# A change to a kernel

A Trainium2 kernel in raw Bass. Each change is traced through the code before it is run; then its result is given, and at the end why.

## The inputs

The reference program's inputs, by name, type and shape:

~~~text
x: float32 [1250, 768]
src: int32 [41250]
dst: int32 [41250]
edge_type_34: int32 [41250]
L0_gnn_norm_g: float32 [768]
L0_gnn_norm_b: float32 [768]
L0_gnn_W1: float32 [768, 768]
L0_gnn_a_src1: float32 [4, 192]
L0_gnn_a_dst1: float32 [4, 192]
L0_gnn_b1: float32 [768]
L0_gnn_W2: float32 [768, 192]
L0_gnn_a_src2: float32 [2, 96]
L0_gnn_a_dst2: float32 [2, 96]
L0_gnn_b2: float32 [192]
L0_gnn_Wu: float32 [960, 768]
L0_gnn_bu: float32 [768]
L1_gnn_W_rel: float32 [34, 768, 768]
L1_gnn_W_root: float32 [768, 768]
L1_gnn_b_rgcn: float32 [768]
L1_gnn_W_gcn: float32 [768, 768]
L1_gnn_b_gcn: float32 [768]
~~~

## The kernel

This version passes the check below. Parts that the changes do not touch are left out, as marked.

~~~python
from contextlib import ExitStack
import concourse.bass as bass
from concourse import mybir
ALU = mybir.AluOpType
ACT = mybir.ActivationFunctionType
AX = mybir.AxisListType
F32, F32R, F16, BF16, I32 = (mybir.dt.float32, mybir.dt.float32r, mybir.dt.float16,
                             mybir.dt.bfloat16, mybir.dt.int32)
ABSMAX = bass.bass_isa.ReduceOp.absmax
P = 128
def cdiv(a, b):
    return -(-a // b)
def program(nc, x, src, dst, etype, norm_g, norm_b, W1, a_src1, a_dst1, b1, W2, a_src2, a_dst2, b2,
            Wu, bu, W_rel, W_root, b_rgcn, W_gcn, b_gcn, out):
    N, D = x.shape
    E = src.shape[0]
    R = W_rel.shape[0]
# ... lines 18 to 20 left out
    NT = cdiv(N, P)
    KT = D // P
    LAST = N - (NT - 1) * P
    EPS, SLOPE, BIG = 1e-5, 0.2, 1e30
    XBITS = 10
    XSCALE = float(1 << XBITS)
    def rows(n):
        return LAST if n == NT - 1 else P
# ... lines 29 to 31 left out
    UE = UT * P
    UNITS = (E + NT * UE) // UE
    ET = UNITS * UT
    CW = N + R
    BANK = 512
    CBANKS = [(a, min(a + BANK, CW)) for a in range(0, CW, BANK)]
    NBANKS = [(a, min(a + BANK, N)) for a in range(0, N, BANK)]
# ... lines 39 to 41 left out
    with ctx:
        def sb(name, shape, dt):
            return ctx.enter_context(nc.sbuf_tensor(name, shape, dt))
        def sem(name):
            return ctx.enter_context(nc.semaphore(name))
        bank = [ctx.enter_context(nc.psum_tensor(f"bank{i}", [P, BANK], F32)) for i in range(8)]
        A0 = 0
        B0 = A0 + NT * CW * 4
        H0 = B0 + NT * N * 4
        M0 = H0 + NT * H1 * (C1 + 1) * 4
        V0 = M0 + NT * N * 2
# ... lines 53 to 68 left out
        ident = sb("ident", [P, P], F32)
        ones = sb("ones", [P, P], F32)
        tri = sb("tri", [P, P], F32)
        iota = sb("iota", [P, N], F16)
# ... lines 73 to 79 left out
        unit_bucket = sb("unit_bucket", [P, UNITS], I32)
# ... lines 81 to 88 left out
        mx = sb("mx", [P, NT, H1], F32)
        zz = sb("zz", [P, NT, H1], F32)
        lmax = sb("lmax", [P, NT, H1], F32)
# ... lines 92 to 99 left out
        rel_inv = src_s[:, 0:NT * R].rearrange("p (b r) -> p b r", r=R)
# ... lines 101 to 112 left out
        y_dram = [nc.dram_tensor(f"y_half{q}", (R * N, CH), F32, kind="Internal").ap() for q in range(HALVES)]
        w_dram = nc.dram_tensor("rel_inv_dram", (NT * P * R, 1), F32, kind="Internal").ap()
        credit_dram = nc.dram_tensor("credit_dram", (4, 16), F32, kind="Internal").ap()
        x1_dram = nc.dram_tensor("x1_dram", (N, D), F32, kind="Internal").ap()
# ... lines 117 to 130 left out
        bu_f, bt_f = (view(ia[0] + 4 * k, [n]) for k, n in ((0, UNITS), (UNITS, ET)))
        assert ia[0] + 4 * (UNITS + ET) <= B0
# ... lines 133 to 135 left out
        TILE = 5000
        wkA = A0 + NT * D * 4
        ring = [view(wkA + TILE * i, [N]) for i in range(4)]
# ... lines 139 to 141 left out
        xnT = view(B0, [KT, N])
        cT = view(B0, [NT, N])
        xs = view(H0, [NT, D])
        h1a = view(H0, [NT, H1, C1 + 1])
        o1T = view(H0, [KT, N])
# ... lines 147 to 149 left out
        mask = view(M0, [NT, N], BF16)
# ... lines 151 to 156 left out
        oh_d = view(B0 + KT * N * 4, [DU * UT, P], F16)
        assert UNITS % (2 * DU) == 0
# ... lines 159 to 161 left out
        bc1 = view(rowsV, [N])
        bcL = view(rowsV + TILE, [N])
        diag = view(rowsV + 2 * TILE, [NT, P])
        vecV = rowsV + 2 * TILE + NT * P * 4
        iota_i = view(V0, [N], I32)
# ... lines 167 to 170 left out
        o2T = view(V0 + 2 * D * 4, [H2, N], F32, C2)
# ... lines 172 to 177 left out
        XH = view(H0, [KT, N], F16)
        XL = view(H0 + KT * N * 2, [KT, N], F16)
        WB = KT * CH * 4
        w_raw = [view(A0 + i * WB, [KT, CH]) for i in range(2)]
        w_hi = [view(A0 + 2 * WB + i * WB, [KT, CH], F16) for i in range(2)]
        w_lo = [view(A0 + 2 * WB + i * WB + WB // 2, [KT, CH], F16) for i in range(2)]
        ybuf = [view(A0 + 4 * WB + i * CH * 4, [CH]) for i in range(4)]
        graw = [view(A0 + 4 * WB + (4 + i) * CH * 4, [CH]) for i in range(UT)]
        graw += [view(M0 + NT * D * 4 + i * CH * 4, [CH]) for i in range(UT)]
        hs = view(M0, [NT, D])
        hs_flat = view(M0, [NT * D])
        Wg = view(A0, [KT, D])
        HK = KT // HALVES
        uT = view(A0 + 2 * WB, [HK, N])
        share = view(H0, [NT, D])
        afterV = M0 + NT * D * 4
        ot = [view(afterV + i * D * 4, [D]) for i in range(2)]
        x1t = [view(afterV + (2 + i) * D * 4, [D]) for i in range(2)]
# ... lines 196 to 203 stand in the diff
        std_ready = sem("std_ready")
        var_ready = sem("var_ready")
        xn_ready = sem("xn_ready")
        w1a_ready = sem("w1a_ready")
        xnT_psum, xnT_ready = sem("xnT_psum"), sem("xnT_ready")
        s1_ready, s2_ready = sem("s1_ready"), sem("s2_ready")
        h_psum, h_ready = sem("h_psum"), sem("h_ready")
        part_tot, part_psum = sem("part_tot"), sem("part_psum")
        oh_lane, oh_ready, oh_fields, oh_types, oh_free = (sem(n) for n in (
            "oh_lane", "oh_ready", "oh_fields", "oh_types", "oh_free"))
        sort_psum, sorted_ready = sem("sort_psum"), sem("sorted_ready")
        units_ready = sem("units_ready")
        cnt_oh, cnt_diff, cnt_square, cnt_dst = (sem(n) for n in ("cnt_oh", "cnt_diff", "cnt_square", "cnt_dst"))
        cnt_psum, cnt_copied = sem("cnt_psum"), sem("cnt_copied")
        counts_ready, mask_ready, h_ones = sem("counts_ready"), sem("mask_ready"), sem("h_ones")
        rel_inv_ready, rel_inv_stored = sem("rel_inv_ready"), sem("rel_inv_stored")
        deg_summed, deg_ready, deg_sqrt = sem("deg_summed"), sem("deg_ready"), sem("deg_sqrt")
        cT_psum, cT_ready = sem("cT_psum"), sem("cT_ready")
        row_loaded = sem("row_loaded")
        a2_loaded, w2a_ready = sem("a2_loaded"), sem("w2a_ready")
        class Gat:
            def __init__(g, name, H, C, s, h, res, brow):
                g.H, g.C, g.s, g.h, g.res, g.brow = H, C, s, h, res, brow
                g.per = BANK // (C + 1)
# ... lines 228 to 233 stand in the diff
                return bank[b // g.per][0:r, at + lo:at + (g.C + 1 if hi is None else hi)]
        gat1 = Gat("gat1", H1, C1, s1, h1a, out1, row_a)
        gat2 = Gat("gat2", H2, C2, s2, h2, out2, b2row)
        o1T_psum, o1T_ready = sem("o1T_psum"), sem("o1T_ready")
        h2_psum, h2_ready = sem("h2_psum"), sem("h2_ready")
        o2T_psum, o2T_ready = sem("o2T_psum"), sem("o2T_ready")
        wu_loaded = sem("wu_loaded")
        xt_loaded = [sem(f"xt_loaded{i}") for i in range(XB)]
        xT_psum, xT_ready, y_psum, y_var, y_std, x1_ready = (sem(n) for n in (
            "xT_psum", "xT_ready", "y_psum", "y_var", "y_std", "x1_ready"))
        x1T_psum, x1_hi, x1_lo = (sem(n) for n in ("x1T_psum", "x1_hi", "x1_lo"))
        x1_stored = [sem("x1_stored0"), sem("x1_stored1")]
        w_loaded = [sem("w_loaded0"), sem("w_loaded1")]
# ... lines 247 to 278 left out
        PER = cdiv(UNITS, 2 * (PAIRS - 2))
        AGG_PAIRS = UNITS // (2 * PER)
        SPLIT_AT = [1, 4, 7][:PER]
        UNIT_AT = [4, 7, 10][:PER]
        assert R % 2 == 0 and UNITS == AGG_PAIRS * 2 * PER and UNITS % 2 == 0 and AGG_PAIRS <= PAIRS - 2
# ... lines 284 to 290 left out
        SUM_GROUPS = [(g, k) for g in range(len(NBANKS)) for k in range(HK)]
        UB = 3
        PIECES = []
        for j, (g, k) in enumerate(SUM_GROUPS):
            if NBANKS[g][1] - NBANKS[g][0] == BANK:
# ... lines 296 to 307 left out
        REST = UNITS - PARTS * PART
        assert REST == 2 * len(PIECES)
        CHAIN = 5
        assert UNITS % (2 * IDXB) == 0 and 2 * PER % IDXB == 0
# ... lines 312 to 315 left out
        def yslot(j, n):
            return (j * NT + n) % YB
        def yuse(q, i, j, n):
            return i * (2 * NT // YB) + (q * R * NT // YB + (j * NT + n) // YB)
        def unit(q, i, m, c):
            return i * m + (c + q * UNITS), c % 2, i * (m // 2) + (c // 2 + q * (UNITS // 2))
        class Count:
            def __init__(self, s):
                self.s, self.n = s, 0
            def add(self, ins, k=1):
                self.n += k
                ins.then_inc(self.s, k)
                return self.n
# ... lines 329 to 339 stand in the diff
            sp.dma_start(W2s[:, :, 0:D2], W2.rearrange("(k p) o -> p k o", p=P)).then_inc(w2_loaded, 16)
            for t, v in ((a_src2, a2s), (a_dst2, a2d)):
                sp.dma_start(v, t.rearrange("h c -> (h c)").partition_broadcast(P)).then_inc(a2_loaded, 16)
            sp.dma_start(b2row, b2.partition_broadcast(P)).then_inc(a2_loaded, 16)
            sp.wait_ge(rel_inv_ready, 1)
            sp.dma_start(w_dram.rearrange("(b p r) one -> p b (r one)", b=NT, p=P), rel_inv[:, :, :])\
                .then_inc(rel_inv_stored, 16)
            sp.wait_ge(gat1.out, H1 * gat1.banks)
            sp.dma_start(row_a[:, :], bu.partition_broadcast(P)).then_inc(row_loaded, 16)
            sp.wait_ge(gat2.max, NT * H2)
            sp.dma_start(Wux, Wu[0:D, :].rearrange("(k p) o -> p k o", p=P)).then_inc(wu_loaded, 16)
            sp.dma_start(Wuo, Wu[D:D + D2, :].rearrange("(k p) o -> p k o", p=C2)).then_inc(wu_loaded, 16)
            W_rel_v = W_rel.rearrange("r (k p) o -> p r k o", p=P)
# ... lines 353 to 361 left out
            sp.wait_ge(gat2.out, H2 * gat2.banks)
            for n in range(NT):
# ... lines 364 to 369 left out
                if n == XB - 1:
                    sp.wait_ge(o2T_ready, H2 * len(NBANKS))
# ... lines 372 to 381 left out
            for i in range(YB):
                sp.dma_start(credit_dram[i:i + 1, :], ones[0:1, 0:16]).then_inc(y_stored[i], 16)
            def store(q, i, j):
                for n in range(NT):
                    sp.wait_ge(r_copied, step(q, i, j) * NT + (n + 1 + RB))
                    sp.dma_start(y_dram[q][bass.ds((i * 2 + j) * N + n * P, rows(n)), :],
# ... lines 388 to 410 left out
        def _(pool):
            n = Count(pool_seq)
            nc.gpsimd.iota(iota_i, pattern=[[1, N]], base=0, channel_multiplier=0).then_inc(iota_ready, 1)
            nc.gpsimd.memset(ones[:, :], 1.0).then_inc(const_ready, 1)
# ... lines 415 to 418 left out
            n.add(nc.gpsimd.memset(ident[:, :], 0.0))
            n.add(nc.gpsimd.memset(tri[:, :], 1.0))
            pool.wait_ge(pool_seq, 2)
            nc.gpsimd.affine_select(out=ident[:, :], in_=ident[:, :], compare_op=ALU.not_equal, fill=1.0, base=0,
# ... lines 423 to 425 left out
            pool.wait_ge(xnT_psum, len(NBANKS) * KT)
            nc.gpsimd.memset(h1a[:, :, :, C1:C1 + 1], 1.0).then_inc(h_ones, 1)
            with pool.Fori(0, EC // NL) as i:
                for k in range(NL):
                    c = i * NL + k
                    pool.wait_ge(oh_lane, c + 1)
                    nc.gpsimd.tensor_tensor(oh_l[0:EP, k, 3, :], oh_l[0:EP, k, 0, :],
                                            typ_f[:, bass.ds(c, 1)].broadcast_to([EP, P]), ALU.mult).then_inc(oh_types, 1)
            pool.wait_ge(sorted_ready, 3)
            with pool.Fori(0, UNITS // DU) as i:
                for j in range(DU):
                    u = i * DU + j
                    pool.wait_ge(cnt_psum, u * len(CBANKS) + 1)
                    off = oh_d[:, j * UT:(j + 1) * UT, :]
                    nc.gpsimd.tensor_tensor(off, iota[:, 0:P].unsqueeze(1).broadcast_to([P, UT, P]),
                                            dst_s[:, bass.ds(u * UT, UT)].unsqueeze(2).broadcast_to([P, UT, P]),
# ... lines 442 to 449 stand in the diff
                pool.nop(nofuse=True)
                nc.gpsimd.partition_all_reduce(wgm[:, c], wabs[:, c], P, ABSMAX).then_inc(w_gmax, 1)
            def weigh(u):
                nc.gpsimd.tensor_copy(idx_now[:, 0, :], idx_w[:, bass.ds(u * UT, UT)]).then_inc(idx_copied, 1)
                pool.wait_ge(idx_copied, u + 1)
                pool.nop(nofuse=True)
                for t in range(UT):
                    nc.gpsimd.indirect_dma_start(
                        out=w_now[:, t:t + 1], out_offset=None, in_=w_dram,
                        in_offset=bass.IndirectOffsetOnAxis(ap=idx_now[:, 0, t:t + 1], axis=0)).then_inc(w_loaded_now[t], 16)
                for t in range(UT):
                    pool.wait_ge(w_loaded_now[t], (u + 1) * 16)
                nc.gpsimd.tensor_copy(w_s[:, bass.ds(u * UT, UT)], w_now[:, :]).then_inc(edge_w, 1)
# ... lines 463 to 465 left out
            def gather(q, i, m, c):
                V, place, _ = unit(q, i, m, c)
                pool.wait_ge(idx_copied, i * m + (c + UNITS + q * (UNITS + 1) + 1))
# ... lines 469 to 504 left out
            with pool.Fori(0, UNITS // (2 * IDXB)) as i:
# ... lines 506 to 516 left out
        def _(act):
            col = lambda v: v.rearrange("(k p) -> p k", p=P)
            with nc.allow_non_contiguous_dma(reason="short vectors, a few hundred elements"):
                act.dma_start(gcol[:, :], col(norm_g)).then_inc(vec_loaded, 16)
                act.dma_start(bcol[:, :], col(norm_b)).then_inc(vec_loaded, 16)
            act.dma_start(a1s, a_src1.rearrange("h c -> (h c)").partition_broadcast(P)).then_inc(vec_loaded, 16)
            act.dma_start(a1d, a_dst1.rearrange("h c -> (h c)").partition_broadcast(P)).then_inc(vec_loaded, 16)
# ... lines 524 to 526 left out
            act.wait_ge(vec_loaded, 64)
            for g in range(len(NBANKS)):
                a, b = NBANKS[g]
# ... lines 530 to 535 left out
            def h_copy(i):
# ... lines 537 to 539 left out
                if q == HALVES - 1:
                    nc.scalar.copy(s1[0:r, n, :], bank[H_BANK + i % HB][0:r, CH:CH + 2 * H1]).then_inc(s1_ready, 1)
                nc.scalar.copy(h1a[0:r, n, q * hh:(q + 1) * hh, 0:C1],
# ... lines 543 to 561 left out
            nc.scalar.copy(src_s[:, :], bank[0][:, 0:ET]).then_inc(sorted_ready, 1)
            nc.scalar.activation(dst_s[:, :], bank[1][:, 0:ET], ACT.Copy, bias=-1.0).then_inc(sorted_ready, 1)
            nc.scalar.copy(typ_s[:, :], bank[2][:, 0:ET]).then_inc(sorted_ready, 1)
            act.wait_ge(units_ready, 1)
            nc.scalar.copy(credit[:, 0:1], ones[:, 0:1]).then_inc(cnt_copied, len(CBANKS))
            def dst_onehot(i, c):
                act.wait_ge(cnt_square, i * DU + (c + 1))
                off = oh_d[:, c % DU * UT:(c % DU + 1) * UT, :]
                nc.scalar.activation(off, off, ACT.Relu, bias=ones[:, 0:1], scale=-1.0).then_inc(cnt_dst, 1)
            def count_copy(i, c):
                b = act.value_load(unit_bucket[0:1, bass.ds(i * DU + c, 1)], min_val=0, max_val=NT - 1)
                for j, (lo, hi) in enumerate(CBANKS):
                    act.wait_ge(cnt_psum, i * (DU * len(CBANKS)) + ((c + DU - 1) * len(CBANKS) + j + 2))
                    nc.scalar.copy(countsf[:, bass.ds(b * CW + lo, hi - lo)],
                                   bank[j][:, 0:hi - lo]).then_inc(cnt_copied, 1)
            dst_onehot(0, 0)
            dst_onehot(0, 1)
            with act.Fori(0, UNITS // DU - 1) as i:
                for c in range(DU):
                    count_copy(i, c)
                    dst_onehot(i, c + 2)
            count_copy(0, UNITS - DU)
# ... lines 584 to 601 stand in the diff
                def leaky(i):
                    h, c = divmod(i, NT)
                    r = rows(c)
                    if c == 0:
                        act.wait_ge(g.bc, g.H + 2 * h + 1)
                    if i >= 4:
                        act.wait_ge(g.pv, i - 3)
                    nc.scalar.activation(ring[i % 4][0:r, :], bc1[0:r, :], ACT.Identity,
                                         bias=mx[0:r, c, h:h + 1]).then_inc(g.lk, 1)
# ... lines 611 to 616 stand in the diff
                    if c + 1 < NT:
                        leaky(i + 1)
                    r = rows(c)
                    act.wait_ge(g.t, i + 1)
                    nc.scalar.activation(ring[i % 4][0:r, :], ring[i % 4][0:r, :], ACT.Exp).then_inc(g.ex, 1)
                    if h + 1 < g.H and c == NT - 2:
                        act.wait_ge(g.lk, NT * (h + 1))
                        row(g.H + 2 * h + 2, bc1)
                    if h + 1 < g.H and c == NT - 1:
                        leaky(i + 1)
                        act.wait_ge(g.t, NT * (h + 1))
                        row(g.H + 2 * h + 3, bcL)
            gat(gat1)
            for g, (a, b) in enumerate(NBANKS):
                for k in range(KT):
                    i = g * KT + k
                    act.wait_ge(o1T_psum, i + 1)
                    nc.scalar.copy(o1T[:, k, a:b], bank[i % 6][:, 0:b - a]).then_inc(o1T_ready, 1)
            for n in range(NT):
                r = rows(n)
                act.wait_ge(h2_psum, n + 1)
                nc.scalar.copy(s2[0:r, n, :], bank[n % 4][0:r, D2:D2 + 2 * H2]).then_inc(s2_ready, 1)
                nc.scalar.copy(h2[0:r, n, :, 0:C2],
                               bank[n % 4][0:r, 0:D2].rearrange("p (h c) -> p h c", h=H2)).then_inc(h2_ready, 1)
            gat(gat2)
            for j in range(H2):
                for g, (a, b) in enumerate(NBANKS):
                    i = j * len(NBANKS) + g
                    act.wait_ge(o2T_psum, i + 1)
                    nc.scalar.copy(o2T[:, j, a:b], bank[i][0:C2, 0:b - a]).then_inc(o2T_ready, 1)
# ... lines 647 to 659 left out
            def x_copy(n):
# ... lines 661 to 664 left out
                for j in range(2):
                    k0, k1 = (0, 4) if j == 0 else (4, KT)
                    ins = nc.scalar.copy(xT[n % 2][:, k0:k1, 0:r],
# ... lines 668 to 700 left out
            nc.scalar.copy(credit[:, 1:2], ones[:, 0:1]).then_inc(e_hi, 2 * UT)
            nc.scalar.copy(credit[:, 3:4], ones[:, 0:1]).then_inc(r_copied, RB)
            high(0, 0, 1)
            for q in range(HALVES):
                if q:
                    act.wait_ge(edge_w, UNITS)
# ... lines 707 to 719 left out
            def sums_out(q, j):
                g, k = SUM_GROUPS[j]
                a, b = NBANKS[g]
                act.wait_ge(uT_psum, q * len(SUM_GROUPS) + j + 1)
                nc.scalar.copy(uT[:, k, a:b], bank[j % UB][:, 0:b - a]).then_inc(uT_ready, 1)
# ... lines 725 to 745 left out
            piece_out(len(PIECES) - 1)
            for kind, j in FINAL:
                if kind == "sums":
                    sums_out(1, j)
                else:
                    act.wait_ge(o_var, j + 1)
                    nc.scalar.activation(sd[0:rows(j), j:j + 1], rstd[0:rows(j), j:j + 1], ACT.Sqrt).then_inc(o_std, 1)
        @block.vector
        def _(dve):
            seq = Count(dve_seq)
            def after(ins):
                dve.wait_ge(dve_seq, seq.add(ins))
            dve.wait_ge(iota_ready, 1)
# ... lines 759 to 767 stand in the diff
            dve.wait_ge(std_ready, 1)
            after(nc.vector.reciprocal(rstd[:, :], sd[:, :]))
            for n in range(NT):
                r = rows(n)
                nc.vector.tensor_scalar(xs[0:r, n, :], xs[0:r, n, :], mv[0:r, n, 0:1], rstd[0:r, n:n + 1],
                                        ALU.subtract, ALU.mult).then_inc(xn_ready, 1)
            dve.wait_ge(w1_loaded, 16)
            dve.wait_ge(vec_loaded, 64)
            for k in range(KT):
                for j, a in enumerate((a1s, a1d)):
                    after(nc.vector.tensor_tensor(prod, W1s[:, k, 0:D], a, ALU.mult))
                    ins = nc.vector.tensor_reduce(W1s[:, k, D + j * H1:D + (j + 1) * H1],
                                                  prod.rearrange("p (h c) -> p h c", h=H1), AX.X, ALU.add)
                    after(ins)
            nc.vector.memset(prod[:, 0:1], 0.0).then_inc(w1a_ready, 1)
            dve.wait_ge(idx_loaded, 48)
# ... lines 784 to 790 left out
            for k in range(NT):
                after(nc.vector.tensor_scalar(ohb[:, k, :], dbk_f, float(k), None, ALU.is_equal))
                after(nc.vector.tensor_tensor_scan(scan[:, k, :], ones_e, ohb[:, k, :], 0.0, ALU.mult, ALU.add))
# ... lines 794 to 800 left out
            after(nc.vector.tensor_tensor_scan(uend, ones[:, 0:NT], fcnt, 0.0, ALU.mult, ALU.add))
            after(nc.vector.tensor_tensor(ustart, uend, fcnt, ALU.subtract))
            after(nc.vector.tensor_scalar(base, ustart, float(UE), -1.0, ALU.mult, ALU.add))
            after(nc.vector.tensor_tensor(base[0:EP], base[0:EP], bank[6][0:EP, 0:NT], ALU.add))
            for k in range(NT):
                after(nc.vector.scalar_tensor_tensor(scan[:, k, :], scan[:, k, :], base[0:EP, k:k + 1], ohb[:, k, :],
                                                     ALU.add, ALU.mult))
# ... lines 808 to 814 left out
            after(nc.vector.tensor_scalar(bu_f, iota[:, 0:UNITS], uend[:, 0:1], None, ALU.is_ge))
            for k in range(1, NT - 1):
                after(nc.vector.scalar_tensor_tensor(bu_f, iota[:, 0:UNITS], uend[:, k:k + 1], bu_f, ALU.is_ge, ALU.add))
            after(nc.vector.tensor_copy(bt_f.rearrange("p (u t) -> p u t", t=UT),
                                        bu_f.unsqueeze(2).broadcast_to([P, UNITS, UT])))
            nc.vector.tensor_copy(unit_bucket[:, :], bu_f).then_inc(units_ready, 1)
            with dve.Fori(0, EC // NL) as i:
                for k in range(NL):
# ... lines 823 to 827 left out
                    if k % 3 == 0:
                        nc.vector.tensor_scalar(oh_l[0:EP, k, 1, :], iota[0:EP, 0:P], lane_f[:, at], src_f[:, at],
                                                ALU.is_equal, ALU.mult)
# ... lines 831 to 834 left out
            nc.vector.scalar_tensor_tensor(idx_y[:, 0:ET], typ_s[:, :], float(N), src_s[:, :], ALU.mult, ALU.add)
            after(nc.vector.scalar_tensor_tensor(bt_f, bt_f, float(P), dst_s[:, :], ALU.mult, ALU.add))
            after(nc.vector.scalar_tensor_tensor(bt_f, bt_f, float(R), typ_s[:, :], ALU.mult, ALU.add))
            after(nc.vector.tensor_scalar(idx_w[:, :], bt_f, 0.0, None, ALU.max))
            with dve.Fori(0, UNITS // 2) as i:
                for j in range(2):
                    u = i * 2 + j
                    dve.wait_ge(cnt_psum, u * len(CBANKS) + ((DU - 2) * len(CBANKS) + 1))
                    nc.vector.tensor_tensor(oh_s[:, j * UT:(j + 1) * UT, N:CW],
                                            iota[:, 0:R].unsqueeze(1).broadcast_to([P, UT, R]),
                                            typ_s[:, bass.ds(u * UT, UT)].unsqueeze(2).broadcast_to([P, UT, R]),
                                            ALU.is_equal)
                    for t in range(UT):
                        at = bass.ds(u * UT + t, 1)
                        s = j * UT + t
                        nc.vector.tensor_scalar(oh_s[:, s, 0:N], iota[:, 0:N], src_s[:, at], None,
                                                ALU.is_equal).then_inc(cnt_oh, 1)
            dve.wait_ge(cnt_copied, (UNITS + 1) * len(CBANKS))
            for b in range(NT - 1, 0, -1):
                after(nc.vector.tensor_tensor(counts[:, b, :], counts[:, b, :], counts[:, b - 1, :], ALU.subtract))
            for b in range(NT):
                r = rows(b)
                ins = nc.vector.tensor_tensor(counts[0:r, b, b * P:b * P + r], counts[0:r, b, b * P:b * P + r],
                                              ident[0:r, 0:r], ALU.add)
# ... lines 859 to 865 stand in the diff
                                        ALU.mult).then_inc(mask_ready, 1)
            def rsqrt(r, sq, v):
                after(nc.vector.reciprocal(r, sq))
                after(nc.vector.tensor_tensor(v, v, r, ALU.mult))
                after(nc.vector.tensor_tensor(v, v, r, ALU.mult))
# ... lines 871 to 887 stand in the diff
                        if i >= 2:
                            dve.wait_ge(g.max, i - 1)
                        nc.vector.tensor_tensor_reduce(ring[i % 2], bc1, mask[:, b, :], 1.0, -3e38, ALU.add, ALU.max,
                                                       mx[:, b, h:h + 1]).then_inc(g.max, 1)
                dve.wait_ge(g.max, NT * g.H)
                if g is gat1:
                    dve.wait_ge(deg_summed, 1)
                    nc.vector.tensor_scalar(deg[:, 0:NT - 1], bank[0][:, 0:NT - 1], 1.0, None, ALU.max)
                    nc.vector.tensor_scalar(deg[0:LAST, NT - 1:NT], bank[0][0:LAST, NT - 1:NT], 1.0, None,
                                            ALU.max).then_inc(deg_ready, 1)
                z, l = zz[:, :, 0:g.H], lmax[:, :, 0:g.H]
                after(nc.vector.tensor_tensor(z, mx[:, :, 0:g.H], g.s[:, :, g.H:2 * g.H], ALU.add))
# ... lines 900 to 907 stand in the diff
                    if c == 0:
                        dve.wait_ge(g.bc, g.H + 2 * h + 2)
                    dve.wait_ge(g.lk, i + 1)
                    nc.vector.scalar_tensor_tensor(ring[i % 4][0:r, :], bcL[0:r, :], g.s[0:r, c, h:h + 1],
                                                   ring[i % 4][0:r, :], ALU.add, ALU.max).then_inc(g.t, 1)
                def normalise(h):
                    dve.wait_ge(g.pv, NT * (h + 1))
                    for k in range(g.banks):
                        tiles = range(k * g.per, min((k + 1) * g.per, NT))
                        full = [b for b in tiles if rows(b) == P]
                        den = bank[k][:, 0:g.per * (g.C + 1)].rearrange("p (a c) -> p a c", c=g.C + 1)[:, 0:len(full), g.C]
                        ins = nc.vector.reciprocal(rden[:, full[0]:full[-1] + 1], den)
                        for b in tiles:
                            if b not in full:
                                ins = nc.vector.reciprocal(rden[0:rows(b), b:b + 1], g.acc(b, rows(b), g.C))
                        after(ins)
                        for b in tiles:
                            r = rows(b)
                            at = slice(h * g.C, (h + 1) * g.C)
                            ins = nc.vector.scalar_tensor_tensor(g.res[0:r, b, at], g.acc(b, r, 0, g.C), rden[0:r, b:b + 1],
# ... lines 928 to 935 stand in the diff
                    r = rows(c)
                    if (i + 1) % NT:
                        minus(i + 1)
                    dve.wait_ge(g.ex, i + 1)
                    dve.wait_ge(cT_ready, NT * len(NBANKS)) if i == 0 else None
                    nc.vector.scalar_tensor_tensor(ring[i % 4][0:r, :], ring[i % 4][0:r, :], 1.0, cT[0:r, c, :],
# ... lines 942 to 949 stand in the diff
            dve.wait_ge(mask_ready, NT)
            dve.wait_ge(row_loaded, 16)
# ... lines 952 to 957 stand in the diff
            for k in range(KT):
                for j, a in enumerate((a2s, a2d)):
                    after(nc.vector.tensor_tensor(prod2, W2s[:, k, 0:D2], a, ALU.mult))
                    after(nc.vector.tensor_reduce(W2s[:, k, D2 + j * H2:D2 + (j + 1) * H2],
                                                  prod2.rearrange("p (h c) -> p h c", h=H2), AX.X, ALU.add))
            nc.vector.memset(credit[:, 2:3], 0.0).then_inc(w2a_ready, 1)
            dve.wait_ge(s2_ready, NT)
            gat(gat2)
            def scale(q, i, j):
                c, m = j, step(q, i, j)
                dve.wait_ge(w_loaded[c], wuse(q, i, j) * 16)
                nc.vector.tensor_reduce(wabs[:, c:c + 1], w_raw[c], AX.XY, ALU.max, apply_absolute_value=True)\
                    .then_inc(w_max, 1)
# ... lines 971 to 973 left out
                chain = (
                    (e, bits(wgm), 23, None, ALU.logical_shift_right),
                    (e, e, -1.0, float(127 + 127 + 14), ALU.mult, ALU.add),
                    (e, e, 240.0, 1.0, ALU.min, ALU.max),
                    (f, e, -1.0, float(2 * 127 - XBITS), ALU.mult, ALU.add))
                for k, op in enumerate(chain):
# ... lines 980 to 982 left out
            def low(q, i, j):
# ... lines 984 to 988 left out
                nc.vector.scalar_tensor_tensor(w_lo[c], w_raw[c], wscale[:, c:c + 1], w_hi[c],
                                               ALU.mult, ALU.subtract).then_inc(w_lo_ready, 1)
            dve.wait_ge(row_loaded, 32)
            def x1_low(n):
                r = rows(n)
                dve.wait_ge(x1_hi, n + 1)
                for j in range(2):
                    k0, k1 = (0, 4) if j == 0 else (4, KT)
                    ins = nc.vector.scalar_tensor_tensor(
                        XL[:, k0:k1, n * P:n * P + r],
                        bank[6 + j][:, 0:(k1 - k0) * P].rearrange("p (k n) -> p k n", n=P)[:, :, 0:r], XSCALE,
                        XH[:, k0:k1, n * P:n * P + r], ALU.mult, ALU.subtract)
                ins.then_inc(x1_lo, 1)
            def layernorm(y, r, n, sem_var, sem_std, done_):
# ... lines 1003 to 1009 left out
                nc.vector.tensor_scalar(y[0:r, :], y[0:r, :], mv[0:r, n, 0:1], small[0:r, c],
                                        ALU.subtract, ALU.mult).then_inc(done_, 1)
# ... lines 1012 to 1031 left out
            def edge_low(q, i, m, c):
                V, place, _ = unit(q, i, m, c)
                for t in range(UT):
# ... lines 1035 to 1038 left out
                    nc.vector.scalar_tensor_tensor(agg_lo[:, t, :], graw[place * UT + t], w_s[:, at],
                                                   agg_hi[:, t, :].bitcast(F32), ALU.mult, ALU.subtract).then_inc(e_lo, 1)
# ... lines 1041 to 1074 left out
            def root_add(i, k):
# ... lines 1076 to 1079 left out
                dve.wait_ge(e_added, i * PART + ((HALVES - 1) * UNITS + ROOT_AT[k] + 2))
                dve.wait_ge(root_added, i * ROOTS + (k + ROOTS))
                nc.vector.scalar_tensor_tensor(hs_flat[0:r, o], bank[k][0:r, 0:CH], winv[0:r, q:q + 1], hs_flat[0:r, o],
                                               ALU.mult, ALU.add).then_inc(root_added, 1)
                if q == 0:
                    dve.wait_ge(root_added, i * ROOTS + (k + ROOTS + 1))
                    nc.vector.tensor_scalar(hs_flat[0:r, o], hs_flat[0:r, o], dinv[0:r, bass.ds(n, 1)], None,
                                            ALU.mult).then_inc(scaled, 1)
# ... lines 1088 to 1106 left out
            edge_low(last, 0, 2, UNITS - 1)
            edge_add(last, 0, 2, UNITS - 2, 2 * NT)
            edge_add(last, 0, 2, UNITS - 1, 2 * NT)
            dve.wait_ge(e_added, HALVES * UNITS + 2)
            for n in range(NT):
                r = rows(n)
                nc.vector.tensor_scalar(hs[0:r, n, CH:D], hs[0:r, n, CH:D], dinv[0:r, n:n + 1], None,
                                        ALU.mult).then_inc(scaled, 1)
            for n in range(NT):
# ... lines 1116 to 1121 left out
                for q in range(HALVES):
                    o = slice(q * CH, (q + 1) * CH)
                    ins = nc.vector.scalar_tensor_tensor(y[0:r, o], bank[3 + 2 * (n % 2) + q][0:r, 0:CH],
                                                         dinv[0:r, n:n + 1], share[0:r, n, o], ALU.mult, ALU.add)
# ... lines 1126 to 1128 left out
        def _(pe):
            pe.wait_ge(const_ready, 7)
            for g, (a, b) in enumerate(NBANKS):
                pe.wait_ge(xn_ready, cdiv(b, P))
                for k in range(KT):
# ... lines 1134 to 1136 left out
                    for n in range(a // P, cdiv(b, P)):
                        r = rows(n)
                        ins = nc.tensor.transpose(bank[i % 6][:, n * P - a:n * P - a + r], xs[0:r, n, k * P:(k + 1) * P],
                                                  ident[0:r, 0:r])
                    ins.then_inc(xnT_psum, 1)
            pe.wait_ge(xnT_ready, len(NBANKS) * KT)
# ... lines 1143 to 1152 left out
            pe.wait_ge(w1_loaded, 16)
# ... lines 1154 to 1157 left out
            nc.tensor.matmul(bank[6][:, NT:2 * NT], ones[0:EP, :], small[0:EP, 0:NT], start=True,
# ... lines 1159 to 1181 left out
            for j, (lo, hi) in enumerate(CBANKS):
                ins = nc.tensor.matmul(bank[j][:, 0:hi - lo], zeros[:, :], iota[:, 0:hi - lo], start=True, stop=True)
            ins.then_inc(cnt_psum, (DU - 1) * len(CBANKS) + 1)
            with pe.Fori(0, UNITS // (2 * DU)) as i:
                for jj in range(2 * DU):
                    u = i * (2 * DU) + jj
                    for j, (lo, hi) in enumerate(CBANKS):
                        pe.wait_ge(cnt_copied, u * len(CBANKS) + j + 1)
                        for t in range(UT):
                            if j == 0 and t == 0:
                                pe.wait_ge(cnt_dst, u + 1)
                            if j == 0:
                                pe.wait_ge(cnt_oh, u * UT + t + 1)
                            ins = nc.tensor.matmul(bank[j][:, 0:hi - lo], oh_d[:, jj % DU * UT + t, :],
# ... lines 1196 to 1227 stand in the diff
                row()
                row()
                for h in range(g.H):
                    for c in range(NT):
                        pe.wait_ge(g.p, h * NT + c + 1)
                        rc = rows(c)
                        for b in range(NT):
                            r = rows(b)
                            if c == 0 and h and b % g.per == 0:
                                pe.wait_ge(g.out, g.banks * (h - 1) + b // g.per + 1)
                            ins = nc.tensor.matmul(g.acc(b, r), ring[(h * NT + c) % 4][0:rc, b * P:b * P + r],
                                                   g.h[0:rc, c, h, :], start=(c == 0 and b % g.per == 0),
                                                   stop=(c == NT - 1), skip_group_check=True)
                        ins.then_inc(g.pv, 1)
                        if c in (NT - 3, NT - 2) and h + 1 < g.H:
                            row()
            def degrees(h):
                for n in range(NT * h // H1, NT * (h + 1) // H1):
                    r = rows(n)
                    for c in range(NT):
                        rc = rows(c)
                        ins = nc.tensor.matmul(bank[0][0:r, n:n + 1], cT[0:rc, c, n * P:n * P + r], ones[0:rc, 0:1],
# ... lines 1250 to 1253 left out
            gat(gat1, 1, degrees)
            pe.wait_ge(gat1.out, H1 * gat1.banks)
            for g, (a, b) in enumerate(NBANKS):
                for k in range(KT):
# ... lines 1258 to 1260 left out
                    for n in range(a // P, cdiv(b, P)):
                        r = rows(n)
                        ins = nc.tensor.transpose(bank[i % 6][:, n * P - a:n * P - a + r], out1[0:r, n, k * P:(k + 1) * P],
                                                  ident[0:r, 0:r])
                    ins.then_inc(o1T_psum, 1)
            pe.wait_ge(o1T_ready, len(NBANKS) * KT)
# ... lines 1267 to 1277 left out
            gat(gat2, 2)
            pe.wait_ge(gat2.out, H2 * gat2.banks)
            pe.wait_ge(gat2.bc, 3 * H2)
            for j in range(H2):
                for g, (a, b) in enumerate(NBANKS):
                    i = j * len(NBANKS) + g
                    for n in range(a // P, cdiv(b, P)):
                        r = rows(n)
                        ins = nc.tensor.transpose(bank[i][0:C2, n * P - a:n * P - a + r], out2[0:r, n, j * C2:(j + 1) * C2],
                                                  ident[0:r, 0:r])
                    ins.then_inc(o2T_psum, 1)
            pe.wait_ge(o2T_ready, H2 * len(NBANKS))
            def x1_turn(n):
# ... lines 1291 to 1294 left out
                for k in range(KT):
                    ins = nc.tensor.transpose(bank[6 + k // 4][:, (k % 4) * P:(k % 4) * P + r],
                                              yt[n % 2][0:r, k * P:(k + 1) * P], ident[0:r, 0:r])
                ins.then_inc(x1T_psum, 1)
            def x_turn(n):
                r = rows(n)
                pe.wait_ge(xt_loaded[n % XB], 16 * (n // XB + 1))
                for k in range(KT):
                    ins = nc.tensor.transpose(bank[k // 4][:, (k % 4) * P:(k % 4) * P + r],
                                              xt[n % XB][0:r, k * P:(k + 1) * P], ident[0:r, 0:r])
# ... lines 1305 to 1380 left out
            def sums(q, j, cs):
                g, k = SUM_GROUPS[j]
                a, b = NBANKS[g]
                if cs[0] == 0 and q * len(SUM_GROUPS) + j >= UB:
                    pe.wait_ge(uT_ready, q * len(SUM_GROUPS) + j - UB + 1)
                for c in cs:
# ... lines 1387 to 1390 left out
                    ins = nc.tensor.matmul(bank[j % UB][:, 0:b - a], hs[0:rc, c, at:at + P], cT[0:rc, c, a:b],
# ... lines 1392 to 1402 left out
            for m, (kind, j, cs) in enumerate(PIECES):
# ... lines 1404 to 1414 left out
            pe.wait_ge(e_added, HALVES * UNITS + 2)
# ... lines 1416 to 1424 left out
_INS = ['x', 'src', 'dst', 'edge_type_34', 'L0_gnn_norm_g', 'L0_gnn_norm_b', 'L0_gnn_W1', 'L0_gnn_a_src1',
# ... lines 1426 to 1428 left out
def kernel(**inputs):
# ... lines 1430 to 1439 left out
    for i, (shape, dtype) in enumerate(_OUTS):
# ... lines 1441 to 1446 left out
~~~

## The check

Each version is built for the chip and then run in the instruction-level simulator with its race detector on. The run must end, and the outputs must be finite and agree with the reference within bounds. A version can fail by a data race, a semaphore race, a deadlock, NaN or inf, wrong values, a read of memory that it has not written, or a refusal by the build. The simulator fills memory that was never written with NaN and refuses most reads of bytes that still belong to an earlier tile.

## Change 1, to the kernel above

~~~diff
--- before.py
+++ after.py
@@ -196,8 +196,10 @@
         assert HK * N * 4 <= 2 * WB and NT * D * 4 <= M0 - H0 and afterV + 4 * D * 4 <= V0 + VSIZE
         assert A0 + 4 * WB + 8 * CH * 4 <= B0 and UT * CH * 4 == 2 * D * 4
         assert M0 + NT * D * 4 + UT * CH * 4 <= V0 + VSIZE and M0 + (KT + 1) * D * 4 + D * 4 <= V0 + VSIZE
-        idx_loaded, x_loaded, w1_loaded, w2_loaded, vec_loaded = (sem(n) for n in (
-            "idx_loaded", "x_loaded", "w1_loaded", "w2_loaded", "vec_loaded"))
+        idx_loaded, w1_loaded, w2_loaded, vec_loaded = (sem(n) for n in (
+            "idx_loaded", "w1_loaded", "w2_loaded", "vec_loaded"))
+        XP = 2
+        x_loaded = [sem(f"x_loaded{i}") for i in range(NT // XP)]
         const_ready = sem("const_ready")
         pool_seq, dve_seq = sem("pool_seq"), sem("dve_seq")
         iota_ready = sem("iota_ready")
@@ -228,6 +230,8 @@
                 g.banks = cdiv(NT, g.per)
                 g.diag, g.bc_psum, g.bc = sem(f"{name}_diag"), sem(f"{name}_bc_psum"), sem(f"{name}_bc")
                 g.max, g.lk, g.t, g.ex = sem(f"{name}_max"), sem(f"{name}_lk"), sem(f"{name}_t"), sem(f"{name}_ex")
+                g.shift = sem(f"{name}_shift")
+                g.turned = [0]
                 g.p, g.pv, g.out = sem(f"{name}_p"), sem(f"{name}_pv"), sem(f"{name}_out")
             def acc(g, b, r, lo=0, hi=None):
                 at = (b % g.per) * (g.C + 1)
@@ -329,11 +333,16 @@
         block = ctx.enter_context(nc.Block())
         @block.sync
         def _(sp):
+            for i in range(NT // XP):
+                a = i * XP
+                if i < NT // XP - 1:
+                    sp.dma_start(xs[:, a:a + XP, :], x[a * P:(a + XP) * P, :].rearrange("(n p) d -> p n d", p=P))\
+                        .then_inc(x_loaded[i], 16)
+                else:
+                    for n in range(a, NT):
+                        sp.dma_start(xs[0:rows(n), n, :], x[n * P:n * P + rows(n), :]).then_inc(x_loaded[i], 16)
             for t, v in ((dst, dst_i), (src, src_i), (etype, typ_i)):
                 sp.dma_start(v, t.rearrange("(p c) -> p c", p=EP)).then_inc(idx_loaded, 16)
-            full = (NT - 1) * P
-            sp.dma_start(xs[:, 0:NT - 1, :], x[0:full, :].rearrange("(n p) d -> p n d", p=P)).then_inc(x_loaded, 16)
-            sp.dma_start(xs[0:LAST, NT - 1, :], x[full:N, :]).then_inc(x_loaded, 16)
             sp.dma_start(W1s[:, :, 0:D], W1.rearrange("(k p) o -> p k o", p=P)).then_inc(w1_loaded, 16)
             sp.dma_start(row_a[:, :], b1.partition_broadcast(P)).then_inc(row_loaded, 16)
             sp.wait_ge(counts_ready, 1)
@@ -442,8 +451,24 @@
                                             ALU.subtract).then_inc(cnt_diff, 1)
                     pool.wait_ge(cnt_diff, u + 1)
                     nc.gpsimd.tensor_tensor(off, off, off, ALU.mult).then_inc(cnt_square, 1)
+            def spread(g):
+                columns = [g.s[:, :, h] for h in range(g.H)]
+                for h in range(g.H):
+                    columns += [lmax[:, :, h], zz[:, :, h]]
+                for i, column in enumerate(columns):
+                    if i == g.H:
+                        pool.wait_ge(g.shift, 1)
+                    if i:
+                        pool.wait_ge(g.bc_psum, i)
+                    nc.gpsimd.tensor_tensor(diag, ident[:, :].unsqueeze(1).broadcast_to([P, NT, P]),
+                                            column.unsqueeze(2).broadcast_to([P, NT, P]), ALU.mult).then_inc(g.diag, 1)
+            pool.wait_ge(s1_ready, NT)
+            pool.wait_ge(cnt_copied, (UNITS + 1) * len(CBANKS))
+            spread(gat1)
             pool.wait_ge(o1T_psum, len(NBANKS) * KT)
             nc.gpsimd.memset(h2[:, :, :, C2:C2 + 1], 1.0).then_inc(h_ones, 1)
+            pool.wait_ge(s2_ready, NT)
+            spread(gat2)
             def largest(q, i, j):
                 c = slice(j, j + 1)
                 pool.wait_ge(w_max, step(q, i, j) + 1)
@@ -584,18 +609,20 @@
             dst_onehot(0, UNITS - 1)
             for c in range(UNITS - DU + 1, UNITS):
                 count_copy(0, c)
+            def spread_copy(g, i, dst):
+                act.wait_ge(g.bc_psum, i + 1)
+                for j, (a, b) in enumerate(NBANKS):
+                    ins = nc.scalar.copy(dst[:, a:b], bank[5 + j][:, 0:b - a])
+                ins.then_inc(g.bc, 1)
+            spread_copy(gat1, 0, bc1)
             for c in range(NT):
                 for g, (a, b) in enumerate(NBANKS):
                     i = c * len(NBANKS) + g
                     act.wait_ge(cT_psum, i + 1)
-                    nc.scalar.copy(cT[0:rows(c), c, a:b], bank[i % 6][0:rows(c), 0:b - a]).then_inc(cT_ready, 1)
+                    nc.scalar.copy(cT[0:rows(c), c, a:b], bank[i % 5][0:rows(c), 0:b - a]).then_inc(cT_ready, 1)
             def gat(g):
-                def row(i, dst):
-                    act.wait_ge(g.bc_psum, i + 1)
-                    for j, (a, b) in enumerate(NBANKS):
-                        ins = nc.scalar.copy(dst[:, a:b], bank[5 + j][:, 0:b - a])
-                    ins.then_inc(g.bc, 1)
-                for h in range(g.H):
+                row = lambda i, dst: spread_copy(g, i, dst)
+                for h in range(1 if g is gat1 else 0, g.H):
                     if h:
                         act.wait_ge(g.max, NT * h)
                     row(h, bc1)
@@ -611,6 +638,7 @@
                 act.wait_ge(g.max, NT * g.H)
                 row(g.H, bc1)
                 row(g.H + 1, bcL)
+                act.wait_ge(g.shift, 2)
                 leaky(0)
                 for i in range(g.H * NT):
                     h, c = divmod(i, NT)
@@ -759,9 +787,10 @@
             nc.vector.memset(mv[:, :, :], 1.0)
             nc.vector.memset(deg[:, :], 1.0)
             after(nc.vector.tensor_copy(iota[:, :], iota_i))
-            dve.wait_ge(x_loaded, 32)
             for n in range(NT):
                 r = rows(n)
+                if n % XP == 0:
+                    dve.wait_ge(x_loaded[n // XP], 16 * (XP if n + XP >= NT else 1))
                 nc.vector.bn_stats(stats[0:r, n, 0:6], xs[0:r, n, 0:D // 2])
                 after(nc.vector.bn_stats(stats[0:r, n, 6:12], xs[0:r, n, D // 2:D]))
                 nc.vector.bn_aggr(mv[0:r, n, :], stats[0:r, n, :]).then_inc(var_ready, 1)
@@ -859,7 +888,6 @@
             ins.then_inc(counts_ready, 1)
             dve.wait_ge(counts_ready, 1)
             after(nc.vector.tensor_scalar(rel_inv[:, :, :], counts[:, :, N:CW], 1.0, None, ALU.max))
-            nc.vector.reciprocal(rel_inv[:, :, :], rel_inv[:, :, :]).then_inc(rel_inv_ready, 1)
             dve.wait_ge(h_ready, NT * HALVES)
             for b in range(NT):
                 nc.vector.tensor_scalar(mask[:, b, :], counts[:, b, 0:N], 0.0, -BIG, ALU.is_equal,
@@ -871,17 +899,7 @@
                 after(nc.vector.tensor_scalar(v, v, -0.5, 1.5, ALU.mult, ALU.add))
                 after(nc.vector.tensor_tensor(r, r, v, ALU.mult))
             def gat(g):
-                nd = [0]
-                def spread(colv):
-                    if nd[0]:
-                        dve.wait_ge(g.bc_psum, nd[0])
-                    nd[0] += 1
-                    nc.vector.tensor_tensor(diag, ident[:, :].unsqueeze(1).broadcast_to([P, NT, P]),
-                                            colv.unsqueeze(2).broadcast_to([P, NT, P]), ALU.mult).then_inc(g.diag, 1)
-                spread(g.s[:, :, 0])
                 for h in range(g.H):
-                    if h + 1 < g.H:
-                        spread(g.s[:, :, h + 1])
                     dve.wait_ge(g.bc, h + 1)
                     for b in range(NT):
                         i = h * NT + b
@@ -900,8 +918,9 @@
                 after(nc.vector.scalar_tensor_tensor(l, z, SLOPE, z, ALU.mult, ALU.max))
                 g_src, g_dst = g.s[:, :, 0:g.H], g.s[:, :, g.H:2 * g.H]
                 after(nc.vector.tensor_tensor(z, g_dst, l, ALU.subtract))
-                after(nc.vector.scalar_tensor_tensor(l, g_dst, SLOPE, l, ALU.mult, ALU.subtract))
-                after(nc.vector.tensor_scalar(mx[:, :, 0:g.H], g_src, SLOPE, None, ALU.mult))
+                nc.vector.scalar_tensor_tensor(l, g_dst, SLOPE, l, ALU.mult, ALU.subtract).then_inc(g.shift, 1)
+                nc.vector.tensor_scalar(mx[:, :, 0:g.H], g_src, SLOPE, None, ALU.mult).then_inc(g.shift, 1)
+                dve.wait_ge(g.shift, 2)
                 def minus(i):
                     h, c = divmod(i, NT)
                     r = rows(c)
@@ -928,8 +947,6 @@
                                                                  g.brow[0:r, at], ALU.mult, ALU.add)
                         ins.then_inc(g.out, 1)
                     dve.wait_ge(g.out, g.banks * (h + 1))
-                spread(lmax[:, :, 0])
-                spread(zz[:, :, 0])
                 minus(0)
                 for i in range(g.H * NT):
                     h, c = divmod(i, NT)
@@ -942,8 +959,6 @@
                                                    ALU.min, ALU.mult).then_inc(g.p, 1)
                     if c == 0 and h:
                         normalise(h - 1)
-                    if c in (NT - 3, NT - 2) and h + 1 < g.H:
-                        spread(lmax[:, :, h + 1] if c == NT - 3 else zz[:, :, h + 1])
                     if c == NT - 1 and h + 1 < g.H:
                         minus(i + 1)
                 normalise(g.H - 1)
@@ -952,6 +967,7 @@
             dve.wait_ge(cT_psum, NT * len(NBANKS))
             dve.wait_ge(s1_ready, NT)
             gat(gat1)
+            nc.vector.reciprocal(rel_inv[:, :, :], rel_inv[:, :, :]).then_inc(rel_inv_ready, 1)
             dve.wait_ge(w2_loaded, 16)
             dve.wait_ge(a2_loaded, 48)
             dve.wait_ge(gat1.pv, NT * H1)
@@ -1196,32 +1212,35 @@
                                                    oh_s[:, jj % 2 * UT + t, lo:hi],
                                                    start=False, stop=False, skip_group_check=True)
                         ins.then_inc(cnt_psum, 1)
+            def spread_row(g):
+                done = g.turned[0]
+                pe.wait_ge(g.diag, done + 1)
+                if done:
+                    pe.wait_ge(g.bc, done)
+                g.turned[0] = done + 1
+                flat = diag.rearrange("p n q -> p (n q)")
+                for j, (a, b) in enumerate(NBANKS):
+                    ins = nc.tensor.matmul(bank[5 + j][:, 0:b - a], ones[:, :], flat[:, a:b], start=True, stop=True)
+                ins.then_inc(g.bc_psum, 1)
+            spread_row(gat1)
             pe.wait_ge(counts_ready, 1)
             pe.wait_ge(cnt_copied, (UNITS + 1) * len(CBANKS))
             for c in range(NT):
                 for g, (a, b) in enumerate(NBANKS):
                     i = c * len(NBANKS) + g
-                    if i >= 6:
-                        pe.wait_ge(cT_ready, i - 5)
+                    if i >= 5:
+                        pe.wait_ge(cT_ready, i - 4)
                     for n in range(a // P, cdiv(b, P)):
                         r = rows(n)
-                        ins = nc.tensor.transpose(bank[i % 6][0:rows(c), n * P - a:n * P - a + r],
+                        ins = nc.tensor.transpose(bank[i % 5][0:rows(c), n * P - a:n * P - a + r],
                                                   counts[0:r, n, c * P:c * P + rows(c)], ident[0:r, 0:r])
                     ins.then_inc(cT_psum, 1)
             pe.wait_ge(cT_ready, NT * len(NBANKS))
             def gat(g, ones_wait, beside=None):
-                nb = [0]
-                def row():
-                    pe.wait_ge(g.diag, nb[0] + 1)
-                    if nb[0]:
-                        pe.wait_ge(g.bc, nb[0])
-                    nb[0] += 1
-                    flat = diag.rearrange("p n q -> p (n q)")
-                    for j, (a, b) in enumerate(NBANKS):
-                        ins = nc.tensor.matmul(bank[5 + j][:, 0:b - a], ones[:, :], flat[:, a:b], start=True, stop=True)
-                    ins.then_inc(g.bc_psum, 1)
+                row = lambda: spread_row(g)
                 for h in range(g.H):
-                    row()
+                    if g.turned[0] == h:
+                        row()
                     if beside:
                         beside(h)
                 pe.wait_ge(h_ones, ones_wait)
~~~

### Trace

Step 1. Hunks in order.
- `x_loaded` becomes a list of NT//XP semaphores.
- `Gat` gains `g.shift` and the build-time list `g.turned`.
- SP loads `xs` in pairs of tiles, ahead of the index loads.
- Pool gains `spread(g)`, which writes `diag` from `g.s`, `lmax` and `zz`, for gat1 and gat2.
- ACT gains `spread_copy`, run once for gat1 before the cT copies. cT copies use banks i%5, `gat` skips row 0 for gat1, and a `g.shift` wait precedes `leaky(0)`.
- DVE waits per pair on `x_loaded`, loses all `spread` calls, signals `g.shift`, and moves the `rel_inv` reciprocal after `gat(gat1)`.
- PE gains `spread_row`, run for gat1 before the transposes. cT uses i%5 with `cT_ready, i - 4`, and `gat` skips a row already turned.

Step 2. x loads. `TILE = 5000` holds N fp32 values, which suggests N = 1250, so NT = 10, LAST = 98 and three NBANKS (512, 512, 226). Five semaphores result.
For i=0..3 one DMA covers two full tiles and adds 16. For i=4, n=8 and n=9 each add 16, so 32.
DVE at n=0 waits `x_loaded[0]` 16; at n=4 `x_loaded[2]` 16; at n=8, 8+2>=10 gives 32. Each semaphore is waited only at its full total, which the Trainium skill's DMA page requires: partial counts say nothing about which bytes landed. All tiles are covered, and the last uses `rows(n)`. The index DMAs keep their own semaphore, at 48.

Step 3. PE rows. `spread_row(gat1)` runs with done=0, waits `g.diag` 1 and writes banks 5, 6, 7. Could an earlier reader still hold those banks?
Pool increments `g.diag` only after `pool.wait_ge(cnt_copied, (UNITS + 1) * len(CBANKS))`. ACT's `credit` copy supplies len(CBANKS), and the count copies supply UNITS*len(CBANKS), so only the last count copy meets it. ACT reaches that after its h copies and after `units_ready`, which follows DVE's read of `bank[6]`. The earlier bank users are therefore finished.

Step 4. cT ring. Transpose i=5 reuses bank 0 and waits `cT_ready` 1, meaning copy 0 is done. i=6 waits 2 and reuses bank 1. i=29 waits 25 and reuses bank 4, last held by i=24. ACT reads `bank[i % 5]`, the same index. Bank 5 is no longer in this ring, so ACT's `spread_copy` read of banks 5 to 7 cannot meet a transpose there.

Step 5. Build-time order of `turned`. After the early call it is [1]. In PE's `gat(gat1)`, h=0 skips and h=1 equals 1, so the row turns: `g.diag` 2, `g.bc` 1. The last head leaves H. The two further rows and the later pairs bring the total to 3H. gat2 starts from its own [0], so h=0 turns.
ACT: row 0 was copied early into bc1; the loop starts at 1 for gat1 and at 0 for gat2. `g` is a parameter of `spread_copy` and `spread_row`, so the loop variable `g` of the cT loops does not leak in.

Step 6. Pool column order. `columns` is s[0..H-1], then lmax0, zz0, lmax1, zz1 and so on. ACT takes row H to bc1, H+1 to bcL, then H+2h+2 to bc1 and H+2h+3 to bcL. These match.
For i>0 Pool waits `g.bc_psum` i, so PE has finished reading column i-1 before `diag` is rewritten. gat2's first write has no such wait; it follows `o1T_psum` at len(NBANKS)*KT, and PE issues those transposes after all gat1 rows. The Trainium skill's tensor-engine page states that matmuls complete in program order, so this closes.

Step 7. Who wrote lmax and zz before Pool reads them? zz's last write is inside `after`, so it completed before the `l` instruction, whose `.then_inc(g.shift, 1)` is the first increment. The `mx` instruction adds the second. Can `mx` supply the 1 instead? Both are VectorE instructions on a strict FIFO queue and the first precedes the second, so value 1 comes from `l`. `z` and `l` have disjoint storage from `mx`.
Could gat2 overwrite them while Pool still reads gat1's? DVE in gat1 waits `g.bc` at H+2h+2, for the last h 3H, which follows every Pool diag, PE row and ACT copy.

Step 8. `mx` as ACT bias. It was formerly ordered through DVE's diag; now `act.wait_ge(g.shift, 2)` stands before `leaky(0)`. DVE's own continuation waits 2 also. `mx` is overwritten only after z's read, which is inside `after`. Closed for both layers.

Step 9. Does a cycle arise? ACT waits `bc_psum` 1 before cT; PE row 0 waits `diag` 1; Pool waits `s1_ready` NT and `cnt_copied`, both earlier ACT work. None needs cT or counts_ready. Pool at i=H waits `shift`, which DVE gives after `g.max` reaches NT*H; that needs rows 0..H-1, which Pool has already written.
In the main loop, PE's second row at c=NT-2 needs `bc` H+2h+3, given by ACT's row after `lk` NT*(h+1). `leaky` for c=NT-1 is issued earlier, at c=NT-2, and needs only `pv` three behind. No cycle.

Step 10. Early writes to `diag` and `bc1`, at rowsV. Does anything else live there now? The definition of rowsV is left out. New overlap is with the cT transposes, counts subtraction, mask and W2 loads. counts sits below B0, cT at B0, mask at M0. `W2s`, `a2s` and `b2row` were already being loaded while gat1 used these rows, with DVE waiting for them only after gat1, so they had to be separate. Count one-hots are consumed by then, as `cnt_copied` shows. No printed line shows a conflict.

Step 11. Operands. Pool reads `ident`, `g.s`, `lmax` and `zz`, all SBUF fp32, and writes SBUF, so the no-PSUM rule for GpSimd holds. `ident` was finished before PE's `const_ready` 7, which Pool inherits through `xnT_psum`. Each core reads its own partitions. Padding rows of `g.s` were read over all 128 partitions by the old DVE spread; their initialiser is not printed, and the new reads cover the same bytes later than `s1_ready`.

Step 12. `rel_inv` reciprocal. The clamp before it is inside `after`, and gat1 does not touch `src_s`. SP now blocks on `rel_inv_ready` until gat1 ends on DVE. Does gat1 need SP work behind that? The b1 row, W2, a2 and b2row loads are issued before it; the `bu` load itself waits for `gat1.out`. Pool's w_dram gathers come after gat2. No loop forms, and the bytes stored are the same.

Step 13. Weighing. The riskiest new access is Pool's read of `lmax` and `zz` with ACT's read of `mx`; `pool.wait_ge(g.shift, 1)` and `act.wait_ge(g.shift, 2)` close them. The residual doubt is the unseen rowsV placement and the padding initialiser. The forecast is that the version passes.

Verdict before the run: it passes the check (chance of passing: 86 in 100).

### Result

The version passed the check.

## Why change 1 passed

A near version failed with a data race:

~~~text
RaceCondition: Single-core race (core 0)
READ(mx) without proper synchronization with prior op WRITE(mx) which is DVE instruction #1481, but this READ is only synchronized with DVE instructions through #1480.
Prior Instruction I-7662 : DVE TensorScalarPtr out=[dt.float32@mx_set:[[40, 128], [1, 40]]] in=[dt.float32@s1_set:[[80, 128], [8, 10], [1, 4]], 0.2] op0=AluOpType.mult reverse0=False op1=AluOpType.bypass reverse1=False apply_transpose=False is_tensor_scalar_addr=False is_scalar_tensor_tensor=False is_tensor_tensor_scan=False negate_second_output=False  update:S[dve_seq]++1
[cut]
~~~

From that version to this one:

~~~diff
--- before.py
+++ after.py
@@ -639,4 +639,5 @@
                 row(g.H, bc1)
                 row(g.H + 1, bcL)
+                act.wait_ge(g.shift, 2)
                 leaky(0)
                 for i in range(g.H * NT):
@@ -919,5 +920,6 @@
                 after(nc.vector.tensor_tensor(z, g_dst, l, ALU.subtract))
                 nc.vector.scalar_tensor_tensor(l, g_dst, SLOPE, l, ALU.mult, ALU.subtract).then_inc(g.shift, 1)
-                after(nc.vector.tensor_scalar(mx[:, :, 0:g.H], g_src, SLOPE, None, ALU.mult))
+                nc.vector.tensor_scalar(mx[:, :, 0:g.H], g_src, SLOPE, None, ALU.mult).then_inc(g.shift, 1)
+                dve.wait_ge(g.shift, 2)
                 def minus(i):
                     h, c = divmod(i, NT)
~~~

The weakest place is ACT's first read of `mx` as the bias in `leaky`. In the kernel before the change, DVE itself issued `spread(lmax[:, :, 0])` after `after(nc.vector.tensor_scalar(mx...))`. So the chain `g.diag`, `g.bc_psum`, then ACT's `row` carried the completed `mx` write.

Now Pool starts that spread at `pool.wait_ge(g.shift, 1)`, which only the `l` write reaches. The `mx` write is the next DVE instruction, and the row chain no longer covers it. `act.wait_ge(g.shift, 2)` before `leaky(0)` does, because `mx` adds the second count.

The near version lacks that wait and signals `mx` on `dve_seq` only. Its message says a READ of `mx` is synchronized with DVE "only" through #1480, while the write is #1481, a `TensorScalarPtr` multiplying by 0.2 with `update:S[dve_seq]++1`. That fits `g.shift` 1 ending at the `l` write. The reading instruction is cut from the message; it is likely ACT's `leaky` activation.

The rule comes from the code and the message: a semaphore chain covers only the producer instructions completed before its increment. The Trainium skill's architecture page agrees that engines synchronize only through semaphores. A run on the chip was not run.

The trace in hindsight. The forecast was right. Step 8 decided it: it saw that `mx` had been ordered through DVE's `diag` and that `act.wait_ge(g.shift, 2)` replaces that. Step 7 rightly assigned the value 1 to the `l` write. 

The counts hold: the message's 40 columns of `mx` and 10 by 4 slice of `s1` confirm NT = 10 and H1 = 4.

Step 10 rested on the unseen definition of `rowsV`, and partly on the unprinted place of `counts`. Step 11 left the initialiser of the padding rows open, and step 12 took the place of the `weigh` calls from unprinted lines. The pass settles these doubts for the simulator's check only.

To carry over. When work that carried a semaphore chain moves to another engine and starts at an earlier count, list every buffer whose readers relied on that chain, and check that each reader still waits for that buffer's last write.
